# A change to a kernel

A Trainium2 kernel in Tile for eight cores. Each change is traced through the code before it is run; then its result is given, and at the end why.

## The inputs

From the reference program:

~~~python
kernel_name = 'mk_conv_preact_d2_conv_nchw64_r2_66e8d2'
~~~

The reference program's inputs, by name, type and shape, before any split over the cores:

~~~text
x: bfloat16 [16, 32, 64, 64]
L0_conv_w: bfloat16 [32, 32, 3, 3]
L0_conv_b: bfloat16 [32]
L0_conv_w_child: bfloat16 [32, 32, 3, 3]
L0_conv_b_child: bfloat16 [32]
L0_conv_gate: bfloat16 [1]
L1_conv_dictionary: bfloat16 [512, 256]
~~~

## The kernel

This version passes the check below.

~~~python
import numpy as np
import concourse.tile as tile
from concourse import bass, mybir
from concourse.alu_op_type import AluOpType as A
ACT = mybir.ActivationFunctionType
F32 = mybir.dt.float32
BF = mybir.dt.bfloat16
FR = mybir.dt.float32r
X = mybir.AxisListType.X
KMAX = 5
DEPS = 1e-5
def input_shard_spec():
    return {"x": (("core_a", "core_b", "hbm"), None, None, None)}
def _consts():
    p = np.arange(128)
    ident = np.eye(128, dtype=np.float32)
    mean4 = (p[:, None] % 32 == p[None, :] % 32).astype(np.float32) * 0.25
    m32 = (p[:, None] % 32 == np.arange(32)[None, :]).astype(np.float32)
    tie = np.broadcast_to((1.0 - np.arange(256) * 2.0**-22).astype(np.float32)[None], (128, 256))
    return np.ascontiguousarray(np.concatenate([ident, mean4, m32, tie], axis=1))
def kernel(tc: tile.TileContext, ins: dict, outs: list) -> None:
    nc = tc.nc
    V, S, P, T = nc.vector, nc.scalar, nc.gpsimd, nc.tensor
    x = ins["x"]
    out = outs[0]
    table = nc.inline_tensor(_consts())
    from contextlib import ExitStack
    with ExitStack() as es:
        cst = es.enter_context(tc.sbuf_pool(name="cst", bufs=1))
        wk = es.enter_context(tc.sbuf_pool(name="wk", bufs=2))
        xr = [cst.tile([128, 16, 64], BF, name=f"xr{n}") for n in range(2)]
        for n in range(2):
            eng = nc.sync if n == 0 else nc.scalar
            for q in range(4):
                eng.dma_start(out=xr[n][32 * q:32 * q + 32, :, :],
                              in_=x[n].rearrange("c (hb q) w -> q c hb w", q=4)[q])
        ct = cst.tile([128, 544], F32, name="ct")
        nc.gpsimd.dma_start(out=ct[:], in_=table[:, :])
        w0 = cst.tile([128, 2, 288], BF, name="w0")
        bb = cst.tile([128, 2], BF, name="bb")
        gt = cst.tile([128, 1], BF, name="gt")
        for q in range(4):
            for i, nm in enumerate(("L0_conv_w", "L0_conv_w_child")):
                nc.sync.dma_start(out=w0[32 * q:32 * q + 32, i, :],
                                  in_=ins[nm][:].rearrange("o c a b -> o (c a b)"))
            for i, nm in enumerate(("L0_conv_b", "L0_conv_b_child")):
                nc.gpsimd.dma_start(out=bb[32 * q:32 * q + 32, i:i + 1], in_=ins[nm][:].unsqueeze(1))
        nc.gpsimd.dma_start(out=gt[:], in_=ins["L0_conv_gate"][:].unsqueeze(0).to_broadcast([128, 1]))
        dr = cst.tile([128, 4, 256], BF, name="dr")
        for q in range(4):
            nc.scalar.dma_start(out=dr[32 * q:32 * q + 32, :, :],
                                in_=ins["L1_conv_dictionary"][:].rearrange("(c q j) n -> q c j n", q=4, j=4)[q])
        ident = ct[:, 0:128]
        mean4 = ct[:, 128:256]
        m32 = ct[:, 256:288]
        tie = ct[:, 288:544]
        identb = cst.tile([128, 128], BF, name="identb")
        V.tensor_copy(identb[:], ident)
        onesr = cst.tile([128, 128], FR, name="onesr")
        ones1 = cst.tile([128, 128], F32, name="ones1")
        P.memset(ones1[:], 1.0)
        S.copy(onesr[:], ones1[:])
        x1 = [cst.tile([128, 16, 64], F32, name=f"x1_{n}") for n in range(2)]
        z = [cst.tile([128, 2, 4, 4, 32], FR, name=f"z{n}") for n in range(2)]
        x1s = [cst.tile([128, 4, 4, 64], F32, name=f"x1s{n}") for n in range(2)]
        Dn = cst.tile([128, 4, 256], FR, name="Dn")
        Dnb = cst.tile([128, 4, 256], BF, name="Dnb")
        DT = cst.tile([128, 2, 4, 4, 32], BF, name="DT")
        Ghi = cst.tile([128, 2, 256], BF, name="Ghi")
        Glo = cst.tile([128, 2, 256], BF, name="Glo")
        with ExitStack() as es2:
            st = es2.enter_context(tc.sbuf_pool(name="st", bufs=1))
            ps = es2.enter_context(tc.psum_pool(name="ps", bufs=1))
            sg = st.tile([128, 1], F32, name="sg")
            S.activation(sg[:], gt[:], ACT.Sigmoid)
            wsum = st.tile([128, 2], F32, name="wsum")
            for i in range(2):
                V.tensor_reduce(out=wsum[:, i:i + 1], in_=w0[:, i, :], op=A.add, axis=X,
                                apply_absolute_value=True)
            psm = ps.tile([128, 2], F32, name="psm")
            T.matmul(psm[:], ones1[:], wsum[:], start=True, stop=True)
            sc = st.tile([128, 2], F32, name="sc")
            V.tensor_scalar(out=sc[:], in0=psm[:], scalar1=1.0 / (4 * 9216), scalar2=1e-5,
                            op0=A.mult, op1=A.max)
            hs = st.tile([128, 2], F32, name="hs")
            nhs = st.tile([128, 2], F32, name="nhs")
            V.tensor_scalar(out=hs[:], in0=sc[:], scalar1=0.5, scalar2=None, op0=A.mult)
            V.tensor_scalar(out=nhs[:], in0=sc[:], scalar1=-0.5, scalar2=None, op0=A.mult)
            sc2 = st.tile([128, 1], F32, name="sc2")
            V.tensor_tensor(out=sc2[:], in0=sc[:, 1:2], in1=sg[:], op=A.mult)
            tern = []
            for i in range(2):
                wv = w0[:, i, :].rearrange("p (c t) -> p t c", t=9)
                tn = st.tile([128, 9, 32], F32, name=f"tn{i}")
                V.tensor_scalar(out=tn[:], in0=wv, scalar1=nhs[:, i:i + 1], scalar2=None, op0=A.is_lt)
                tq = st.tile([128, 9, 32], F32, name=f"tq{i}")
                V.scalar_tensor_tensor(out=tq[:], in0=wv, scalar=hs[:, i:i + 1], in1=tn[:],
                                       op0=A.is_gt, op1=A.subtract)
                tern.append(tq)
            we = st.tile([128, 9, 32], F32, name="we")
            V.tensor_scalar(out=we[:], in0=tern[1][:], scalar1=sc2[:], scalar2=None, op0=A.mult)
            V.scalar_tensor_tensor(out=we[:], in0=tern[0][:], scalar=sc[:, 0:1], in1=we[:],
                                   op0=A.mult, op1=A.add)
            wt = st.tile([128, 9, 32], F32, name="wt")
            V.transpose(wt[:].rearrange("p a b -> p (a b)"), we[:].rearrange("p a b -> p (a b)"))
            W = st.tile([128, 6, 4, 32], FR, name="W")
            P.memset(W[:].bitcast(F32), 0.0)
            for q in range(4):
                sl = slice(32 * q, 32 * q + 32)
                for dy in range(3):
                    pi = q + 1 - dy
                    src = wt[sl, 3 * dy:3 * dy + 3, :]
                    if 0 <= pi <= 3:
                        P.tensor_copy(W[sl, 0:3, pi, :], src)
                    elif pi < 0:
                        P.tensor_copy(W[sl, 3:6, 3, :], src)
                    else:
                        P.tensor_copy(W[sl, 3:6, 0, :], src)
            beff = st.tile([128, 1], F32, name="beff")
            V.scalar_tensor_tensor(out=beff[:], in0=bb[:, 1:2], scalar=sg[:], in1=bb[:, 0:1],
                                   op0=A.mult, op1=A.add)
            dsq = st.tile([128, 4, 256], FR, name="dsq")
            S.activation(dsq[:].rearrange("p a b -> p (a b)"), dr[:].rearrange("p a b -> p (a b)"), ACT.Square)
            pn = ps.tile([128, 256], F32, name="pn")
            for j in range(4):
                T.matmul(pn[:], onesr[:], dsq[:, j, :], start=j == 0, stop=j == 3)
            nrm = st.tile([128, 256], F32, name="nrm")
            S.activation(nrm[:], pn[:], ACT.Sqrt)
            V.tensor_scalar(out=nrm[:], in0=nrm[:], scalar1=1e-10, scalar2=None, op0=A.add)
            inv = st.tile([128, 256], F32, name="inv")
            V.reciprocal(out=inv[:], in_=nrm[:])
            V.tensor_tensor(out=Dn[:], in0=dr[:], in1=inv[:].unsqueeze(1).to_broadcast([128, 4, 256]), op=A.mult)
            S.copy(Dnb[:].rearrange("p a b -> p (a b)"), Dn[:].rearrange("p a b -> p (a b)").bitcast(F32))
            py = [[ps.tile([128, 8, 64], F32, name=f"py{n}{h}") for h in range(2)] for n in range(2)]
            xn = [st.tile([128, 16, 68], FR, name=f"xn{n}") for n in range(2)]
            xe = [st.tile([128, 16, 68], FR, name=f"xe{n}") for n in range(2)]
            for n in range(2):
                P.memset(xe[n][:].bitcast(F32), 0.0)
                P.memset(xn[n][:, :, 0:2].bitcast(F32), 0.0)
                P.memset(xn[n][:, :, 66:68].bitcast(F32), 0.0)
            def moments_to_affine(mv, tag):
                pm = ps.tile([128, 2], F32, name="pm_" + tag, tag="pm")
                T.matmul(pm[:], mean4, mv[:], start=True, stop=True)
                ms = st.tile([128, 2], F32, name="ms_" + tag)
                V.tensor_copy(ms[:], pm[:])
                nv = st.tile([128, 1], F32, name="nv_" + tag)
                V.scalar_tensor_tensor(out=nv[:], in0=ms[:, 0:1], scalar=ms[:, 0:1], in1=ms[:, 1:2],
                                       op0=A.mult, op1=A.subtract)
                ve = st.tile([128, 1], F32, name="ve_" + tag)
                V.tensor_scalar(out=ve[:], in0=nv[:], scalar1=-1.0, scalar2=0.0, op0=A.mult, op1=A.max)
                V.tensor_scalar(out=ve[:], in0=ve[:], scalar1=1e-5, scalar2=None, op0=A.add)
                rs = st.tile([128, 1], F32, name="rs_" + tag)
                S.activation(ve[:], ve[:], ACT.Sqrt)
                V.reciprocal(out=rs[:], in_=ve[:])
                nb = st.tile([128, 1], F32, name="nb_" + tag)
                V.scalar_tensor_tensor(out=nb[:], in0=ms[:, 0:1], scalar=-1.0, in1=rs[:],
                                       op0=A.mult, op1=A.mult)
                return rs, nb
            for n in range(2):
                bs = st.tile([128, 2, 6], F32, name=f"bs{n}")
                for h in range(2):
                    V.bn_stats(out=bs[:, h, :], in_=xr[n][:, 8 * h:8 * h + 8, :].rearrange("p a b -> p (a b)"))
                mv = st.tile([128, 2], F32, name=f"mv{n}")
                V.bn_aggr(out=mv[:], in_=bs[:].rearrange("p a b -> p (a b)"))
                V.scalar_tensor_tensor(out=mv[:, 1:2], in0=mv[:, 0:1], scalar=mv[:, 0:1], in1=mv[:, 1:2],
                                       op0=A.mult, op1=A.add)
                rs, nb = moments_to_affine(mv, f"a{n}")
                V.tensor_scalar(out=xn[n][:, :, 2:66], in0=xr[n][:], scalar1=rs[:], scalar2=nb[:],
                                op0=A.mult, op1=A.add)
                S.activation(xe[n][96:128, 1:16, 2:66], xr[n][96:128, 0:15, :], ACT.Identity,
                             bias=nb[96:128, :], scale=rs[96:128, :])
                S.activation(xe[n][0:32, 0:15, 2:66], xr[n][0:32, 1:16, :], ACT.Identity,
                             bias=nb[0:32, :], scale=rs[0:32, :])
                sm = st.tile([128, 2, 2], F32, name=f"sm{n}")
                for h in range(2):
                    for m in range(6):
                        src = (xn if m < 3 else xe)[n]
                        dx = m % 3
                        T.matmul(py[n][h][:], W[:, m, :, :].rearrange("p a b -> p (a b)"),
                                 src[:, 8 * h:8 * h + 8, 1 + dx:65 + dx], start=m == 0, stop=m == 5)
                    V.scalar_tensor_tensor(out=x1[n][:, 8 * h:8 * h + 8, :], in0=py[n][h][:], scalar=beff[:],
                                           in1=xr[n][:, 8 * h:8 * h + 8, :], op0=A.add, op1=A.add,
                                           accum_out=sm[:, h, 0:1])
                    sq = st.tile([128, 512], BF, name="sq", tag="sq")
                    S.activation(sq[:], x1[n][:, 8 * h:8 * h + 8, :].rearrange("p a b -> p (a b)"), ACT.Square,
                                 accum_out=sm[:, h, 1:2])
                s2 = st.tile([128, 2], F32, name=f"s2{n}")
                V.tensor_tensor(out=s2[:], in0=sm[:, 0, :], in1=sm[:, 1, :], op=A.add)
                V.tensor_scalar(out=s2[:], in0=s2[:], scalar1=1.0 / 1024, scalar2=None, op0=A.mult)
                rs, nb = moments_to_affine(s2, f"b{n}")
                for t in range(2):
                    V.tensor_scalar(out=z[n][:, t].rearrange("p j g r -> p g r j"),
                                    in0=x1[n][:].rearrange("p (g t a) (b j) -> p t g (a b) j", g=4, t=2, j=4)[:, t],
                                    scalar1=rs[:], scalar2=nb[:], op0=A.mult, op1=A.add)
                for pi in range(4):
                    for g in range(4):
                        nc.sync.dma_start(
                            out=x1s[n][32 * g:32 * g + 32, :, pi, :],
                            in_=x1[n][32 * pi:32 * pi + 32, 4 * g:4 * g + 4, :])
            for c in range(2):
                pg = ps.tile([128, 256], F32, name="pg", tag="pn")
                for j in range(4):
                    T.matmul(pg[:], Dn[:, j, 128 * c:128 * c + 128], Dn[:, j, :], start=j == 0, stop=j == 3)
                Gf = st.tile([128, 256], F32, name="Gf", tag="Gf")
                V.tensor_copy(Gf[:], pg[:])
                V.scalar_tensor_tensor(out=Gf[:, 128 * c:128 * c + 128], in0=ident, scalar=DEPS,
                                       in1=Gf[:, 128 * c:128 * c + 128], op0=A.mult, op1=A.add)
                V.tensor_copy(Ghi[:, c, :], Gf[:])
                V.tensor_tensor(out=Glo[:, c, :], in0=Gf[:], in1=Ghi[:, c, :], op=A.subtract)
                pd = ps.tile([128, 512], BF, name="pd", tag="psm")
                for j in range(4):
                    T.transpose(pd[:, 128 * j:128 * j + 128], Dnb[:, j, 128 * c:128 * c + 128], identb[:])
                S.copy(DT[:, c].rearrange("p a b c -> p (a b c)"), pd[:])
        ob = [cst.tile([128, 2, 512], BF, name=f"ob{n}") for n in range(2)]
        with ExitStack() as es3:
            om = es3.enter_context(tc.sbuf_pool(name="om", bufs=1))
            hp = es3.enter_context(tc.psum_pool(name="hp", bufs=1))
            pp = es3.enter_context(tc.psum_pool(name="pp", bufs=1))
            for n in range(2):
                pass
            H = [hp.tile([128, 2, 256], F32, name=f"H{n}") for n in range(2)]
            sig = [[om.tile([128, 2, 256], BF, name=f"sig{n}{k}") for k in range(KMAX)] for n in range(2)]
            At = [[om.tile([128, 2, 2, 128], BF, name=f"At{n}{k}") for k in range(KMAX)] for n in range(2)]
            GA = [[om.tile([128, 2, 2, 128], BF, name=f"GA{n}{k}") for k in range(KMAX - 1)] for n in range(2)]
            GR = [[om.tile([128, 2, 256], FR, name=f"GR{n}{k}") for k in range(KMAX - 1)] for n in range(2)]
            nm = [om.tile([128, 2, 256], F32, name=f"nm{n}") for n in range(2)]
            mx = [om.tile([128, 2, KMAX], F32, name=f"mx{n}") for n in range(2)]
            xg = [om.tile([128, 2, KMAX], F32, name=f"xg{n}") for n in range(2)]
            Pm = [om.tile([128, 2, 4, 4], F32, name=f"Pm{n}") for n in range(2)]
            for n in range(2):
                P.tensor_copy(nm[n][:], tie.unsqueeze(1).to_broadcast([128, 2, 256]))
                P.memset(xg[n][:], 0.0)
                P.memset(Pm[n][:], 1.0)
            for n in range(2):
                for h in range(2):
                    for j in range(4):
                        T.matmul(H[n][:, h, :],
                                 z[n][:, h, j].rearrange("p g r -> p (g r)"),
                                 Dn[:, j, :], start=(h == 0 and j == 0), stop=(j == 3), skip_group_check=True)
            def step(n, k):
                absH = om.tile([128, 2, 256], F32, name=f"absH{n}", tag=f"absH{n}")
                sgn = om.tile([128, 2, 256], BF, name=f"sgn{n}", tag=f"sgn{n}")
                S.activation(absH[:], H[n][:], ACT.Abs)
                S.activation(sgn[:], H[n][:], ACT.Sign)
                scr = om.tile([128, 2, 256], F32, name=f"scr{n}", tag=f"scr{n}")
                for t in range(2):
                    V.tensor_tensor_reduce(out=scr[:, t, :], in0=absH[:, t, :], in1=nm[n][:, t, :],
                                           op0=A.mult, op1=A.max, scale=1.0, scalar=0.0,
                                           accum_out=mx[n][:, t, k:k + 1])
                    V.scalar_tensor_tensor(out=sig[n][k][:, t, :], in0=scr[:, t, :], scalar=mx[n][:, t, k:k + 1],
                                           in1=sgn[:, t, :], op0=A.is_equal, op1=A.mult)
                if k < KMAX - 1:
                    s2 = om.tile([128, 2, 256], BF, name=f"s2q{n}", tag=f"s2q{n}")
                    P.tensor_tensor(out=s2[:], in0=sig[n][k][:], in1=sig[n][k][:], op=A.mult)
                    P.tensor_tensor(out=nm[n][:], in0=nm[n][:], in1=s2[:], op=A.subtract)
                pt = pp.tile([128, 2, 2, 128], BF, name="pt", tag="pt", bufs=1)
                for t in range(2):
                    for c in range(2):
                        T.transpose(pt[:, c, t, :], sig[n][k][:, t, 128 * c:128 * c + 128], identb[:])
                S.copy(At[n][k][:], pt[:])
                a = At[n][k]
                e = om.tile([128, 2, KMAX], F32, name=f"e{n}", tag=f"e{n}", bufs=2)
                m = k
                if m:
                    pdg = pp.tile([128, 2, m, 32], F32, name="pdg", tag="pdg", bufs=2)
                    for t in range(2):
                        for c in range(2):
                            for j in range(m):
                                for g in range(4):
                                    T.matmul(pdg[32 * g:32 * g + 32, t, j, :], a[:, c, t, 32 * g:32 * g + 32],
                                             GA[n][j][:, c, t, 32 * g:32 * g + 32],
                                             start=(t == 0 and c == 0 and j == 0), stop=(c == 1),
                                             tile_position=(0, 32 * g), skip_group_check=True)
                if k < KMAX - 1:
                    pga = pp.tile([128, 2, 2, 128], F32, name="pga", tag="gg", bufs=3)
                    for c in range(2):
                        for c2 in range(2):
                            T.matmul(pga[:, c].rearrange("p a b -> p (a b)"), Ghi[:, c2, 128 * c:128 * c + 128],
                                     a[:, c2].rearrange("p a b -> p (a b)"),
                                     start=(c == 0 and c2 == 0), stop=c2 == 1, skip_group_check=True)
                    S.copy(GA[n][k][:], pga[:])
                    pgr = pp.tile([128, 2, 256], F32, name="pgr", tag="gg", bufs=3)
                    for t in range(2):
                        for i, (gg, c2) in enumerate(((Ghi, 0), (Ghi, 1), (Glo, 0), (Glo, 1))):
                            T.matmul(pgr[:, t, :], a[:, c2, t, :], gg[:, c2, :],
                                     start=(t == 0 and i == 0), stop=i == 3, skip_group_check=True)
                    S.copy(GR[n][k][:], pgr[:])
                if m == 0:
                    V.tensor_scalar(out=e[:, :, 0:1], in0=mx[n][:, :, 0:1], scalar1=-1.0, scalar2=None, op0=A.mult)
                else:
                    mk = om.tile([128, 2, m, 32], F32, name=f"mk{n}", tag=f"mk{n}{m}")
                    V.tensor_tensor(out=mk[:].rearrange("p t j q -> p (t j) q"),
                                    in0=pdg[:].rearrange("p t j q -> p (t j) q"),
                                    in1=m32.unsqueeze(1).to_broadcast([128, 2 * m, 32]), op=A.mult)
                    g = om.tile([128, 2, m], F32, name=f"g{n}", tag=f"g{n}{m}")
                    V.tensor_reduce(out=g[:], in_=mk[:], op=A.add, axis=X)
                    if m == 1:
                        b = g
                    else:
                        pr = om.tile([128, 2, m, m], F32, name=f"pr{n}", tag=f"pr{n}{m}")
                        V.tensor_tensor(out=pr[:], in0=Pm[n][:, :, :m, :m],
                                        in1=g[:].unsqueeze(2).to_broadcast([128, 2, m, m]), op=A.mult)
                        b = om.tile([128, 2, m], F32, name=f"b{n}", tag=f"b{n}{m}")
                        V.tensor_reduce(out=b[:], in_=pr[:], op=A.add, axis=X)
                    gb = om.tile([128, 2, m], F32, name=f"gb{n}", tag=f"gb{n}{m}")
                    V.tensor_tensor(out=gb[:], in0=g[:], in1=b[:], op=A.mult)
                    cc = om.tile([128, 2, 1], F32, name=f"cc{n}", tag=f"cc{n}")
                    if m == 1:
                        ww = gb
                    else:
                        ww = om.tile([128, 2, 1], F32, name=f"ww{n}", tag=f"ww{n}")
                        V.tensor_reduce(out=ww[:], in_=gb[:], op=A.add, axis=X)
                    V.tensor_scalar(out=cc[:], in0=ww[:], scalar1=1.0 - DEPS, scalar2=1.0, op0=A.min, op1=A.subtract)
                    rn = om.tile([128, 2, 1], F32, name=f"rn{n}", tag=f"rn{n}")
                    V.reciprocal(out=rn[:], in_=cc[:])
                    V.tensor_tensor(out=e[:, :, m:m + 1], in0=mx[n][:, :, k:k + 1], in1=rn[:], op=A.mult)
                    V.scalar_tensor_tensor(out=e[:, :, 0:m], in0=b[:], scalar=-1.0,
                                           in1=e[:, :, m:m + 1].to_broadcast([128, 2, m]), op0=A.mult, op1=A.mult)
                    if k < KMAX - 1:
                        vrow = Pm[n][:, :, m, 0:m]
                        P.tensor_tensor(out=vrow, in0=b[:], in1=rn[:].to_broadcast([128, 2, m]), op=A.mult)
                        P.tensor_copy(Pm[n][:, :, 0:m, m], vrow)
                        P.tensor_scalar(out=Pm[n][:, :, m, m:m + 1], in0=rn[:], scalar1=-1.0, scalar2=1.0,
                                        op0=A.mult, op1=A.mult)
                        o2 = om.tile([128, 2, m, m], F32, name=f"o2{n}", tag=f"o2{n}{m}")
                        for t in range(2):
                            P.tensor_tensor(out=o2[:, t], in0=Pm[n][:, t, m, 0:m].unsqueeze(2).to_broadcast([128, m, m]),
                                            in1=b[:, t].unsqueeze(1).to_broadcast([128, m, m]), op=A.mult)
                        P.tensor_tensor(out=Pm[n][:, :, 0:m, 0:m], in0=Pm[n][:, :, 0:m, 0:m], in1=o2[:], op=A.subtract)
                V.tensor_tensor(out=xg[n][:, :, 0:m + 1], in0=xg[n][:, :, 0:m + 1], in1=e[:, :, 0:m + 1], op=A.add)
                if k < KMAX - 1:
                    for t in range(2):
                        for j in range(m + 1):
                            dg = om.tile([128, 128], FR, name="dg", tag="dg", bufs=8)
                            if j % 2 == 0:
                                V.tensor_scalar(out=dg[:], in0=ident, scalar1=e[:, t, j:j + 1], scalar2=None, op0=A.mult)
                            else:
                                S.activation(dg[:], ident, ACT.Copy, scale=e[:, t, j:j + 1])
                            T.matmul(H[n][:, t, :], dg[:], GR[n][j][:, t, :], start=False, stop=j == m,
                                     skip_group_check=True)
            def finish(n):
                for t in range(2):
                    pc = pp.tile([128, 2, 128], F32, name="pc", tag="gg", bufs=3)
                    for j in range(KMAX):
                        dg = om.tile([128, 128], BF, name="dgb", tag="dgb", bufs=8)
                        V.tensor_scalar(out=dg[:], in0=identb[:], scalar1=xg[n][:, t, j:j + 1], scalar2=-1.0,
                                        op0=A.mult, op1=A.mult)
                        for c in range(2):
                            T.matmul(pc[:, c, :], sig[n][j][:, t, 128 * c:128 * c + 128], dg[:],
                                     start=(j == 0 and c == 0), stop=j == KMAX - 1, skip_group_check=True)
                    cf = om.tile([128, 2, 128], BF, name="cf", tag="cf", bufs=2)
                    S.copy(cf[:], pc[:])
                    po = pp.tile([128, 2, 4, 16, 4], F32, name="po", tag="pdg", bufs=2)
                    for c in range(2):
                        for q in range(4):
                            for j in range(4):
                                for g in range(4):
                                    T.matmul(po[32 * g:32 * g + 32, :, q, :, j], DT[:, c, j, q, :],
                                             cf[:, c, 32 * g:32 * g + 32].rearrange("p (a b) -> p a b", a=2),
                                             start=(c == 0 and q == 0 and j == 0), stop=c == 1,
                                             tile_position=(0, 32 * g), skip_group_check=True)
                    V.tensor_tensor(out=ob[n][:, t, :], in0=po[:].rearrange("p a b c d -> p (a b c d)"),
                                    in1=x1s[n][:, 2 * t:2 * t + 2].rearrange("p a b c -> p (a b c)"), op=A.add)
            for k in range(KMAX):
                for n in range(2):
                    step(n, k)
            for n in range(2):
                finish(n)
        ev = cst.tile([128, 8, 2, 2, 512], BF, name="ev")
        mine = cst.tile([128, 2, 2, 512], BF, name="mine")
        for n in range(2):
            V.tensor_copy(mine[:, n], ob[n][:])
        with tc.collective(replica_groups=[list(range(8))], shared_outs=[ev[:]], sems=1) as cc:
            (recv,) = cc.sems
            cc.remote_dma_broadcast_einops(ev[:].rearrange("p r a b f -> p r (a b f)"),
                                           mine[:].rearrange("p a b f -> p (a b f)"), remote_sem=recv,
                                           repeat="R p f -> S p R f")
            cc.wait_inc(recv, 16, acquire=[ev[:]])
        for g in range(4):
            nc.sync.dma_start(
                out=out[:].rearrange("i c (g r) w -> g c i (r w)", g=4)[g],
                in_=ev[32 * g:32 * g + 32].rearrange("p r a b f -> p (r a) (b f)"))
~~~

## The check

Each version is built for the chip and then run in the instruction-level simulator with its race detector on. The run must end, and the outputs must be finite and agree with the reference within bounds. A version can fail by a data race, a semaphore race, a deadlock, NaN or inf, wrong values, a read of memory that it has not written, or a refusal by the build. The simulator fills memory that was never written with NaN and refuses most reads of bytes that still belong to an earlier tile. Tile gives a tile its slot at its first write; tiles of one tag take their slots in the order in which the code first writes them, while other ready work may be reordered; a deadlock over slots is found when the kernel is built. The race detector takes semaphore waits and drains, with what follows from them, as order. Queue order serves between TensorE's matmuls and transposes, except in the row-tile case below; on another engine it does not order a compute instruction's write after an earlier compute instruction's read, whatever the distance. It also counts as data races, when nothing orders them, two engines on one PSUM bank and 32-partition quadrant, reads included; two matmuls from different row tiles of one tiling mode into one bank and quadrant; and two Pool instructions in which different Q7 cores both read or both write the same 16 partitions, the cores being counted from each operand's start partition. A wait on an engine's compute instruction covers its earlier compute instructions. Most reads of SBUF or PSUM bytes last written under another tensor's name are refused, padding included.

## Change 1, to the kernel above

~~~diff
--- before.py
+++ after.py
@@ -2,6 +2,7 @@
 import concourse.tile as tile
 from concourse import bass, mybir
 from concourse.alu_op_type import AluOpType as A
+from concourse.libnrt import PhysicalAddress, get_dma_mask_from_physical, logical_to_physical_core_id
 ACT = mybir.ActivationFunctionType
 F32 = mybir.dt.float32
 BF = mybir.dt.bfloat16
@@ -11,6 +12,10 @@
 DEPS = 1e-5
 def input_shard_spec():
     return {"x": (("core_a", "core_b", "hbm"), None, None, None)}
+def _phys(logical, node_id_4):
+    return logical_to_physical_core_id(logical, node_id_4, trn_type="TRN2")
+def _mask(src, dst):
+    return get_dma_mask_from_physical(src, dst)
 def _consts():
     p = np.arange(128)
     ident = np.eye(128, dtype=np.float32)
@@ -366,17 +371,27 @@
                     step(n, k)
             for n in range(2):
                 finish(n)
-        ev = cst.tile([128, 8, 2, 2, 512], BF, name="ev")
-        mine = cst.tile([128, 2, 2, 512], BF, name="mine")
-        for n in range(2):
-            V.tensor_copy(mine[:, n], ob[n][:])
-        with tc.collective(replica_groups=[list(range(8))], shared_outs=[ev[:]], sems=1) as cc:
-            (recv,) = cc.sems
-            cc.remote_dma_broadcast_einops(ev[:].rearrange("p r a b f -> p r (a b f)"),
-                                           mine[:].rearrange("p a b f -> p (a b f)"), remote_sem=recv,
-                                           repeat="R p f -> S p R f")
-            cc.wait_inc(recv, 16, acquire=[ev[:]])
-        for g in range(4):
-            nc.sync.dma_start(
-                out=out[:].rearrange("i c (g r) w -> g c i (r w)", g=4)[g],
-                in_=ev[32 * g:32 * g + 32].rearrange("p r a b f -> p (r a) (b f)"))
+        ev = [cst.tile([128, 7, 1024], BF, name=f"ev{n}") for n in range(2)]
+        with tc.collective(replica_groups=[list(range(8))], shared_outs=[e_[:] for e_ in ev], sems=2) as cc:
+            for n in range(2):
+                src = ob[n][:].rearrange("p a b -> p (a b)")
+                nc.scalar.dma_start(out=out[n].rearrange("c (g r) w -> g c (r w)", g=4), in_=src)
+                for arm in tc.SwitchCoreId([mybir.EngineType.Pool, mybir.EngineType.SP], n=256):
+                    base = arm.logical - arm.logical % 8
+                    rank = arm.logical % 8
+                    root = _phys(base, arm.node_id_4)
+                    if rank == 0:
+                        total = sum(bin(_mask(_phys(base + r, arm.node_id_4), root)).count("1")
+                                    for r in range(1, 8))
+                        if n == 0:
+                            cc.wait_entry_barrier(synchronizes=[e_[:] for e_ in ev])
+                        cc.wait_inc(cc.sems[n], total, acquire=[ev[n][:]])
+                        for g in range(4):
+                            nc.sync.dma_start(
+                                out=out[:].rearrange("(i n) c (g r) w -> n g c i (r w)", g=4, n=2)[n, g, :, 1:],
+                                in_=ev[n][32 * g:32 * g + 32])
+                    else:
+                        pa = PhysicalAddress.from_phys(root, node_id=arm.node_id_4)
+                        cc.remote_dma(ev[n][:, rank - 1, :], src, remote_sem=cc.sems[n], pid=pa.pnc,
+                                      routing_id=pa.rid,
+                                      dma_engine_mask=_mask(_phys(arm.logical, arm.node_id_4), root))
~~~

### Trace

1. The hunks, in the diff's order.
 - Imports: `PhysicalAddress`, `get_dma_mask_from_physical` and `logical_to_physical_core_id`.
 - Helpers `_phys` and `_mask`, which run in Python at build time.
 - The tail: `ev` of shape [128, 8, 2, 2, 512] becomes two tiles `ev0`, `ev1` of [128, 7, 1024] in `cst`. `mine` and its two VectorE copies go. The collective has `sems=2`.
 - Each core stores `ob[n]` to `out[n]` from the scalar queue. A core switch then splits rank 0 (barrier, wait, four stores per n) from ranks 1 to 7 (one `remote_dma` per n).
 - No PSUM bank, pool tag or compute line before the tail changes.

2. Space. The old tail held `ev` at 8·2·2·512·2 = 32768 bytes per partition and `mine` at 4096. The new one holds 2·7·1024·2 = 28672. The total falls by 8192 bytes, so space closes.

3. Removal of `mine`. `V.tensor_copy(mine[:, n], ob[n][:])` gathered both images into one tile as the broadcast source. Now `src = ob[n][:].rearrange("p a b -> p (a b)")` is read directly, with shape [128, 1024] BF. `ob[n]` is written only in `finish(n)` by `V.tensor_tensor(out=ob[n][:, t, :], ...)` for t = 0 and 1, columns 0 to 511 and 512 to 1023. All 1024 columns and 128 partitions are written: `po` covers four 32-row groups and 2·4·16·4 = 512 columns. The name is unchanged, and Tile tracks VectorE-write to DMA-read. Nothing later rewrites `ob`, so no write follows those reads.

4. Layout of the local store. Partition 32g + c of `ob[n]` holds channel c of row group g, as `x1s[n][32 * g:32 * g + 32, :, pi, :]` shows. Its free index is (t, row in half, w), hence 16 rows of 64. The destination `out[n].rearrange("c (g r) w -> g c (r w)", g=4)` walks g, c, 1024 in that order. Element 0 of partition 32 is g = 1, c = 0, row 16 on both sides. The last is partition 127: g = 3, c = 31, rows 48 to 63. Values agree.

5. Shape of that store. Is [4, 32, 1024] against [128, 1024] acceptable? The element counts are 131072 on each side. The g and c strides are 1024 and 4096, so they do not merge into one DRAM dimension. The SBUF side is a plain 128-partition walk through dim 0, so no later dim steps partitions, which the Trainium skill's DMA page warns against. The printed lines do not show whether the builder wants equal shapes; the hardware rule is met. This remains a residual build risk.

6. Index of the remote images. Input shards give two images per core, so global image 2·rank + n belongs to rank r. The old store mapped `(r a)` in the same order. The new store uses `"(i n) c (g r) w -> n g c i (r w)"` with n=2, then `[n, g, :, 1:]`: shape [32, 7, 1024] over i = 1 to 7. Its source `ev[n][32 * g:32 * g + 32]` is [32, 7, 1024]. Rank 1 writes slot 0, read as i = 1, image 2 + n. Rank 4 writes slot 3, image 8 + n. Rank 7 writes slot 6, image 14 + n. The local store covers images 0 and 1 on rank 0. No two stores overlap, and all 16 images are written there.

7. Semaphores. Each sender raises `cc.sems[n]` on the root, restricted to the engines in `_mask(own, root)`. The root waits for `total`, the sum of the seven popcounts. The DMA page says that each participating engine posts a +1 after its data. If each mask bit is one engine, the full `total` is reachable only when all seven transfers have landed. The old constant 16 belongs to a different primitive, a broadcast with its own engine split, so it does not bind this sum. Could n=1 arrivals meet the n=0 wait? They use `cc.sems[1]`, a separate semaphore, so an early second transfer cannot fill the first count. The mask arguments are the same (src, root) on both sides, with the same node id in each arm.

8. Entry order. Could a sender write `ev` before the root is ready? `ev0` and `ev1` are listed in `shared_outs` and live in `cst` with one slot per name; neither has an earlier tile in that slot, and no core writes them locally. Rank 0 issues no remote write, and calls `cc.wait_entry_barrier(synchronizes=[...])` once, at n = 0, before its first wait. The ready signals of a collective are those that peers wait for. The body of the sender's wait is inside `remote_dma` and is not printed.

9. Deadlock. The root waits on sends; the senders wait on nothing that the root does after its barrier. At n = 1 no sender depends on the root's n = 0 stores, which read `ev[0]` while the sends write `ev[1]`. No cycle forms. The arms name Pool and SP, and the stores are on `nc.sync`, which is SP. The scalar store lies outside the arms.

10. Read of `ev` on the root. `acquire=[ev[n][:]]` ties the stores to the wait. All seven slots of 1024 columns on 128 partitions are written by the seven senders, so no unwritten byte is read. Ranks 1 to 7 never read their own `ev`.

11. Output on ranks 1 to 7. These cores write only `out[0]` and `out[1]`, with their own images, and leave images 2 to 15 unwritten. If the outputs of every core are compared, they fail. The printed lines do not state which core's `out` is read. The gather to `base`, the first core of the group, is consistent with an output taken from there, and no printed line contradicts it.

12. Weighing. No fault is certain from the printed lines. The risks are the unequal shape in step 5 and the unwritten outputs in step 11. The riskiest new access is the root's read of `ev[n]`, closed by `cc.wait_inc(cc.sems[n], total, acquire=[ev[n][:]])` on a per-image semaphore. The forecast is a pass.

Verdict before the run: it passes the check (chance of passing: 69 in 100).

### Result

The version passed the check.

## Why change 1 passed

A near version read memory that it had not written, or went out of bounds:

~~~text
concourse.bass_interp.WorkerFailure: Worker process crashed during simulation: 4 (exit code 1), 7 (exit code 1)
Worker 4 raised RuntimeError: Attempt to read data for sbuf tensor ev0_2061 (id: 304) accessed memory that's uninitialized
(The other workers' errors are in this exception's `raised`, and on stderr.)
~~~

From that version to this one:

~~~diff
--- before.py
+++ after.py
@@ -376,5 +376,6 @@
             for n in range(2):
                 src = ob[n][:].rearrange("p a b -> p (a b)")
-                for arm in tc.SwitchCoreId([mybir.EngineType.Pool], n=256):
+                nc.scalar.dma_start(out=out[n].rearrange("c (g r) w -> g c (r w)", g=4), in_=src)
+                for arm in tc.SwitchCoreId([mybir.EngineType.Pool, mybir.EngineType.SP], n=256):
                     base = arm.logical - arm.logical % 8
                     rank = arm.logical % 8
@@ -386,4 +387,8 @@
                             cc.wait_entry_barrier(synchronizes=[e_[:] for e_ in ev])
                         cc.wait_inc(cc.sems[n], total, acquire=[ev[n][:]])
+                        for g in range(4):
+                            nc.sync.dma_start(
+                                out=out[:].rearrange("(i n) c (g r) w -> n g c i (r w)", g=4, n=2)[n, g, :, 1:],
+                                in_=ev[n][32 * g:32 * g + 32])
                     else:
                         pa = PhysicalAddress.from_phys(root, node_id=arm.node_id_4)
@@ -391,9 +396,2 @@
                                       routing_id=pa.rid,
                                       dma_engine_mask=_mask(_phys(arm.logical, arm.node_id_4), root))
-        for n in range(2):
-            nc.scalar.dma_start(out=out[n].rearrange("c (g r) w -> g c (r w)", g=4),
-                                in_=ob[n][:].rearrange("p a b -> p (a b)"))
-            for g in range(4):
-                nc.sync.dma_start(
-                    out=out[:].rearrange("(i n) c (g r) w -> n g c i (r w)", g=4, n=2)[n, g, :, 1:],
-                    in_=ev[n][32 * g:32 * g + 32])
~~~

The easiest place to break was the read of `ev[n]`. By default, `cc.wait_inc(cc.sems[n], total, acquire=[ev[n][:]])` executes nothing itself; that core's later accesses to `ev[n]` wait for the count. So the read must sit on a core that receives the sends.

Only rank 0 does. Each sender writes `ev[n][:, rank - 1, :]` with the root's `pid` and `routing_id`; no line writes a sender's own `ev`.

In this version the four `nc.sync.dma_start(... in_=ev[n][32 * g:32 * g + 32])` stand inside `if rank == 0:`, after the `wait_inc`, and SP is added to the `SwitchCoreId` engines. The wait covers seven senders' counts, so all seven slots of 1024 columns are filled.

In the near version the same four stores stood after the loop over arms, so every core ran them. The message names worker 4 reading `ev0_2061` as "uninitialized", and worker 7 crashed too; worker 4, likely rank 3, never receives anything. The join pads such a core's count up to the root's total, so its reads have a count to wait for, but no data. The rule comes from the message and the check: most reads of memory that was never written are refused, as this one was.

On a chip. No chip run of this version is shown, and a pass in the simulator leaves that open.

The trace in hindsight. Step 10 decided it: rank 0's reads follow all seven senders, and "Ranks 1 to 7 never read their own `ev`", which is exactly what the near version broke. Step 9 speaks of the root waiting without noting that `wait_inc` holds no engine. Step 7 rested on an assumption that each mask bit is one engine, and step 8 on the unprinted body of `remote_dma`. The pass settles step 5 (the builder accepts the unequal shapes) and step 11 (the check tolerates ranks 1 to 7 leaving images 2 to 15 unwritten), both for this run only.

To carry over. When an all-core exchange becomes a gather to one root, check that every read of the receive buffer sits in the root's arm, since a declared count on another core brings no data.
